# A change to a kernel

A Trainium2 kernel in raw Bass. Each change is traced through the code before it is run; then its result is given, and at the end why.

## The inputs

From the reference program:

~~~python
kernel_name = 'mk_adaln_ffn_d1_seqx_r8_f2ea4c'
~~~

The reference program's inputs, by name, type and shape:

~~~text
x: float32 [32, 32, 256]
itok_B_0_6: int32 [32]
L0_cond_W: float32 [256, 256]
L0_cond_A: float32 [8, 16, 256]
L0_cond_Bm: float32 [8, 256, 16]
L0_cond_scalings: float32 [8]
L0_ffn_w_gate: float32 [8, 256]
L0_ffn_w1: float32 [8, 704, 256]
L0_ffn_w2: float32 [8, 256, 704]
L0_ffn_w3: float32 [8, 704, 256]
~~~

## The kernel

This version passes the check below. Parts that the changes do not touch are left out, as marked.

~~~python
from contextlib import ExitStack
import concourse.bass as bass
from concourse import mybir
P = 128
TOKENS = 1024
DIM = 256
KC = DIM // P
HALF = 512
HALVES = TOKENS // HALF
BATCH, SEQ = 32, 32
ADAPTERS, RANK = 8, 16
EXPERTS = 8
HIDDEN = 704
FULL = HIDDEN // P
TAIL = HIDDEN - FULL * P
TILES = TOKENS // P
PAIRS = EXPERTS // 2
TOP = 2
ITEM_COLS = 2 * KC * P
TAILS_AT = FULL * ITEM_COLS
DOWN_AT = TAILS_AT + KC * 2 * TAIL
W_COLS = DOWN_AT + FULL * DIM
STACK_AT = W_COLS
HI_COLS = W_COLS + DIM
SLOT_COLS = HI_COLS + W_COLS
RING = 4
RING_SHIFT = 2
PIECES = [slice(0, 2 * ITEM_COLS), slice(2 * ITEM_COLS, DOWN_AT), slice(DOWN_AT, W_COLS)]
HI_PIECES = [PIECES[0], PIECES[1], slice(DOWN_AT, HI_COLS)]
RAW_LOADS = [16, 16, 48]
PK_A = 0
PK_W = PK_A + KC * P
PK_B = PK_W + KC * DIM
PK_G = PK_B + DIM
PK_S = PK_G + KC * EXPERTS
PK_COLS = PK_S + 1
SLOTS = (TOP * TOKENS + EXPERTS * (P - 1)) // P
STEPS = 3
ITEMS = SLOTS * STEPS
WIDTH = [4 * P, 4 * P, 3 * P]
UNITS = [2 * P, 2 * P, P + TAIL]
CHOICES = TOP * TILES
SELECTED = 1
GU_BANKS = 4
HBUFS = 3
WARM_UP = 11
DIRECT = 3
SENT = SLOTS - DIRECT
PER_WORD = 6
WORDS = (SLOTS + 1) // PER_WORD
BITS = 4
GATHERED = [(1, 4), (4, 6), (6, 10), (10, 14), (14, 18), (18, 21), (21, SLOTS), (SLOTS, SLOTS)]
SCATTERED = {4: (0, 2), 5: (2, 4), 6: (4, 5), 7: (5, 7)}
PACE = 42
SHARES_AT = ITEMS - 15
SHARES_BEHIND = 15
STAGED = 1
STAGED_LOW = 3
Q_IN = 128.0
LUT_MIN = -128.0
EXP_POLY = [1.2659316303564871e-11, 9.735014572243017e-09, 6.169693278934574e-06,
            0.0031588352285325527, 1.2130615711212158, 310.5437927246094, 39749.59375]
KEY_OFFSET = 8.0 * (1 - LUT_MIN / 2)
ROUND_SIGNED = 1.5 * 2.0 ** 23
ROUND_POSITIVE = 2.0 ** 23
ALU = mybir.AluOpType
ACT = mybir.ActivationFunctionType
# ... lines 68 to 70 left out
U16 = mybir.dt.uint16
I32 = mybir.dt.int32
U32 = mybir.dt.uint32
AX_X = mybir.AxisListType.X
def moe_kernel(nc, x_dram, pack_dram, idx_dram, w_dram, wtail_dram, comb_dram, out_dram):
    c_dram = nc.dram_tensor("cond_rows", (TOKENS, DIM), F32, kind="Internal").ap()
    y_dram = nc.dram_tensor("expert_rows", (TOP * TOKENS + SLOTS * P, DIM), F32, kind="Internal").ap()
    share_dram = nc.dram_tensor("shares", (P * TOP * TILES, 1), F32, kind="Internal").ap()
    with ExitStack() as ctx:
        def sb(name, shape, dt=F32):
            return ctx.enter_context(nc.sbuf_tensor(name, shape, dt))
        def ps(name):
            return ctx.enter_context(nc.psum_tensor(name, [P, HALF], F32))
        def sem(name):
            return ctx.enter_context(nc.semaphore(name))
        zeros = sb("zeros", [P, P], F32R)
        ident = sb("ident", [P, P])
        before = sb("before", [P, P], F16)
# ... lines 89 to 109 left out
        slot_f = sb("slot_f", [1, SLOTS + 1])
        slot_w = sb("slot_w", [1, SLOTS + 1])
        words_f = sb("words_f", [1, WORDS])
        words = sb("words", [1, WORDS], I32)
        digits = sb("digits", [1, SLOTS + 1])
        pos = sb("pos", [P, CHOICES], U16)
        row_of = sb("row_of", [P, CHOICES], U16)
        slot_of = sb("slot_of", [P, CHOICES], U16)
        hot_r = sb("hot_r", [P, P, CHOICES], F16)
        hot_s = sb("hot_s", [P, SLOTS + 1, CHOICES], F16)
        tok_s = sb("tok_s", [P, SLOTS + 1, CHOICES], F16)
        src_i = sb("src_i", [P, SLOTS + 1], U32)
        dst_a = sb("dst_a", [P, SLOTS + 1])
# ... lines 123 to 134 left out
        rows = sb("rows", [P, SLOTS, DIM])
# ... lines 136 to 142 left out
        raw = sb("raw", [P, HI_COLS])
        stage = rows[:, SLOTS - HI_COLS // DIM:, :].rearrange("p s d -> p (s d)")
        with ExitStack() as early:
            def sb_early(name, shape, dt=F32):
                return early.enter_context(nc.sbuf_tensor(name, shape, dt))
            x = sb_early("x", [P, KC, TOKENS])
            x_hi = sb_early("x_hi", [P, KC, TOKENS], F32R)
            x_lo = sb_early("x_lo", [P, KC, TOKENS], F32R)
            pack = sb_early("pack", [P, PK_COLS])
            pk_hi = sb_early("pk_hi", [P, PK_G], F32R)
            pk_lo = sb_early("pk_lo", [P, PK_G], F32R)
            xa = [sb_early(f"xa{i}", [P, HALF]) for i in range(HALVES)]
            xa_hi = [sb_early(f"xa_hi{i}", [P, HALF], F32R) for i in range(HALVES)]
            xa_lo = [sb_early(f"xa_lo{i}", [P, HALF], F32R) for i in range(HALVES)]
            w_t = sb_early("w_t", [P, KC, KC, P])
            b_t = sb_early("b_t", [P, KC, P])
            c_rows = sb_early("c_rows", [P, TILES, DIM])
            g_both = sb_early("g_both", [P, KC + 1, P], F32R)
            logits = sb_early("logits", [P, TOKENS])
        with ExitStack() as under:
            at_low = ((STAGED_LOW + RING_SHIFT) % RING) * SLOT_COLS + HI_COLS
            under.enter_context(nc.sbuf_tensor("under_raw_low", [P, at_low], F32))
            raw_low = under.enter_context(nc.sbuf_tensor("raw_low", [P, W_COLS], F32))
        w_all = sb("w_all", [P, RING * SLOT_COLS], F32R)
# ... lines 167 to 179 left out
        ya = ps("ya")
# ... lines 181 to 187 left out
        zeros_ready = sem("zeros_ready")
# ... lines 189 to 206 left out
        c_out = sem("c_out")
# ... lines 208 to 212 left out
        picks_ready = sem("picks_ready")
        src_done = sem("src_done")
        src_ready = sem("src_ready")
        dst_done = sem("dst_done")
        dst_ready = sem("dst_ready")
        slots_ready = sem("slots_ready")
        rows_in = [sem(f"rows_in{s}") for s in range(SLOTS)]
        whi_ready = sem("whi_ready")
        stage_in = [sem(f"stage_in{k}") for k in range(len(PIECES))]
        raw_low_in = [sem(f"raw_low_in{k}") for k in range(len(PIECES))]
        raw_free = [sem(f"raw_free{k}") for k in range(len(PIECES) - 1)]
        w_ready = sem("w_ready")
        whi_step = sem("whi_step")
# ... lines 226 to 252 left out
        def tok_of(h):
            return slice(h * HALF, (h + 1) * HALF)
        def as_f32(ap):
            return ap.bitcast(F32)
        def ring_at(e):
            return ((e + RING_SHIFT) % RING) * SLOT_COLS
        def hi_part(e, cols):
            return w_all[:, ring_at(e) + cols.start:ring_at(e) + cols.stop]
        def lo_part(e, cols):
            return w_all[:, ring_at(e) + HI_COLS + cols.start:ring_at(e) + HI_COLS + cols.stop]
        def stack_part(e, part):
            return w_all[part, ring_at(e) + STACK_AT:ring_at(e) + STACK_AT + DIM]
        def from_raw(e):
            return stage if e == STAGED else raw_low if e == STAGED_LOW else raw
        def raw_tail(e, part=slice(0, P)):
            return raw_low_tail[part, :] if e == STAGED_LOW else from_raw(e)[part, W_COLS:HI_COLS]
        def landed_of(e):
            return stage_in if e == STAGED else raw_low_in if e == STAGED_LOW else raw_in
        def in_raw_before(e):
            return 0 if e == STAGED + 1 else STAGED_LOW - 1 if e == STAGED_LOW + 1 else e - 1
        def turn_of(e):
            return 0 if e in (STAGED, STAGED_LOW) else e - (e > STAGED) - (e > STAGED_LOW)
        LOW_HALF = slice(0, TAIL)
        def step_of(i):
            return i // STEPS, i % STEPS
# ... lines 278 to 282 left out
        src_at, occ_at, second_at = 0, 256, 256 + SLOTS + 1
        block = ctx.enter_context(nc.Block())
        @block.sync
        def _(sp):
            for kc in range(KC):
                sp.dma_start(x[:, kc, 0:HALF], x_dram[:, kc, 0:HALF]).then_inc(x_in[kc], 16)
            sp.dma_start(x[:, :, HALF:], x_dram[:, :, HALF:]).then_inc(x_in[2], 16)
            def raw_weights(e):
                landed = landed_of(e)
                for k, cols in enumerate(PIECES):
                    if turn_of(e) and k < 2:
                        sp.wait_ge(raw_free[k], turn_of(e))
                    elif turn_of(e):
                        sp.wait_ge(w_ready, in_raw_before(e) + 1)
                    sp.dma_start(from_raw(e)[:, cols], w_dram[e, :, cols]).then_inc(landed[k], 16)
                for half in range(2):
                    sp.dma_start(raw_tail(e, slice(half * TAIL, (half + 1) * TAIL)),
                                 wtail_dram[e // 2, (e % 2) * TAIL:(e % 2 + 1) * TAIL, :]).then_inc(landed[2], 16)
            raw_weights(0)
            raw_weights(1)
            sp.wait_ge(xt_done, 1)
            sp.wait_ge(rows_in[1], 16)
            raw_weights(2)
            raw_weights(STAGED_LOW)
            sp.dma_start(y_dram[0:TOP * TOKENS, :].rearrange("(p r) (h d) -> p (r h) d", p=P, h=KC),
                         as_f32(zeros[:, :]).unsqueeze(1).broadcast_to(
                             [P, TOP * TILES * KC, P])).then_inc(rows_zeroed, 16)
            for e in range(4, EXPERTS):
                raw_weights(e)
            sp.wait_ge(w_ready, EXPERTS)
            sp.dma_start(x_back, x_dram[:, :, :]).then_inc(x_back_in, 16)
            sp.wait_ge(scattered, 16 * SENT)
            back = y_dram[0:TOP * TOKENS, :].rearrange("(k t p) d -> k p t d", k=TOP, p=P)
            for b in range(TILES // 2):
# ... lines 317 to 319 left out
            for b in range(KC * HALVES):
                sp.wait_ge(out_ready, b + 1)
                h, c = b // KC, b % KC
                sp.dma_start(out_dram[:, c, tok_of(h)], out_sb[:, c, tok_of(h)]).then_inc(out_stored, 16)
            sp.wait_ge(out_stored, 16 * KC * HALVES)
        @block.gpsimd
        def _(pool):
            nc.gpsimd.memset(as_f32(zeros[:, :]), 0.0).then_inc(zeros_ready, 1)
            nc.gpsimd.memset(as_f32(g_both[:, :, :]), 0.0).then_inc(zeros_ready, 1)
            nc.gpsimd.memset(ident[:, :], 0.0).then_inc(pool_step, 1)
            nc.gpsimd.memset(before[:, :], 1.0).then_inc(pool_step, 1)
            nc.gpsimd.memset(lower[:, :, :], float(P)).then_inc(pool_step, 1)
            nc.gpsimd.iota(adapter_i[:, :], [[0, 1]], base=0, channel_multiplier=1)
            pool.wait_ge(pool_step, 3)
            nc.gpsimd.affine_select(out=ident[:, :], in_=ident[:, :], compare_op=ALU.not_equal, fill=1.0, base=0,
                                    pattern=[[-1, P]], channel_multiplier=1).then_inc(consts_ready, 1)
# ... lines 336 to 356 left out
            nc.gpsimd.iota(slot_no[:, :, :], [[1, SLOTS + 1], [0, EXPERTS]], base=0, channel_multiplier=0,
                           allow_small_or_imprecise_dtypes=True).then_inc(consts_ready, 1)
            def gather(s):
                nc.gpsimd.indirect_dma_start(
                    out=rows[:, s, :], out_offset=None, in_=c_dram[:, :],
                    in_offset=bass.IndirectOffsetOnAxis(ap=src_i[:, s:s + 1], axis=0)).then_inc(rows_in[s], 16)
            def low(e, k):
                cols = PIECES[k]
                return nc.gpsimd.tensor_tensor(lo_part(e, cols), from_raw(e)[:, cols], as_f32(hi_part(e, cols)),
                                               ALU.subtract)
            def gathered_beside(e, k):
                return range(GATHERED[e][0] + k, GATHERED[e][1], len(PIECES))
            def tail_low(e):
                stack = stack_part(e, LOW_HALF)
                return nc.gpsimd.tensor_tensor(stack, raw_tail(e, LOW_HALF), as_f32(stack), ALU.subtract)
            pool.wait_ge(src_ready, 1)
            pool.wait_ge(c_stored, 16 * (TILES // 2))
            for s in range(*GATHERED[0]):
                gather(s)
            def scatter(s):
                pool.wait_ge(dst_ready, 1)
                pool.wait_ge(rows_zeroed, 16)
                pool.wait_ge(y_out, s + 1)
                nc.gpsimd.indirect_dma_start(
                    out=y_dram[:, :], out_offset=bass.IndirectOffsetOnAxis(ap=dst_i[:, s:s + 1], axis=0),
                    in_=rows[:, s, :], in_offset=None).then_inc(scattered, 16)
            def beside_piece(e, k):
                for s in gathered_beside(e, k):
                    gather(s)
                if e in SCATTERED and SCATTERED[e][0] + k < SCATTERED[e][1]:
                    scatter(SCATTERED[e][0] + k)
            pool.wait_ge(w_ready, 1)
            for e in (1, 2, 3):
                for k in range(len(PIECES)):
                    pool.wait_ge(whi_ready, len(PIECES) * e + k + 1)
                    ins = low(e, k)
                    if k < 2:
                        if from_raw(e) is raw:
                            ins.then_inc(raw_free[k], 1)
                        beside_piece(e, k)
                tail_low(e).then_inc(w_ready, 1)
                if e == STAGED:
                    pool.wait_ge(w_ready, e + 1)
                beside_piece(e, 2)
            steps = 0
            for e in range(RING, EXPERTS):
                pool.wait_ge(slots_ready, 1)
                last = nc.gpsimd.value_load(ends_i[0:1, e - RING:e - RING + 1], min_val=1, max_val=SLOTS)
                pool.wait_ge(down_done, last * STEPS)
                pool.sem_inc(ring_free, 1)
                pool.wait_ge(ring_free, e - RING + 1)
                def high(k):
                    pool.wait_ge(raw_in[k], RAW_LOADS[k] * (turn_of(e) + 1))
                    nc.gpsimd.tensor_copy(hi_part(e, HI_PIECES[k]), raw[:, HI_PIECES[k]]).then_inc(whi_step, 1)
                high(0)
                for k in range(len(PIECES)):
                    if k < 2:
                        high(k + 1)
                    steps += 1
                    pool.wait_ge(whi_step, steps)
                    ins = low(e, k)
                    if k < 2:
                        ins.then_inc(raw_free[k], 1)
                        beside_piece(e, k)
                tail_low(e).then_inc(w_ready, 1)
                beside_piece(e, 2)
            nc.gpsimd.iota(tokens, [[1, TOKENS]], base=0, channel_multiplier=0,
                           allow_small_or_imprecise_dtypes=True).then_inc(pool_step, 1)
            for s in range(SCATTERED[EXPERTS - 1][1], SENT):
                pool.wait_ge(hid_done, s + PACE)
                scatter(s)
                if s == SHARES_BEHIND:
# ... lines 429 to 440 left out
        def _(act):
# ... lines 442 to 445 left out
            def copy(out, in_):
                return nc.scalar.activation(out, in_, ACT.Copy)
            def expert_hi(e, k):
                act.wait_ge(landed_of(e)[k], RAW_LOADS[k] * (turn_of(e) + 1))
                if k == 2 and e == STAGED_LOW:
                    copy(hi_part(e, PIECES[k]), from_raw(e)[:, PIECES[k]])
                    copy(stack_part(e, slice(0, P)), raw_tail(e)).then_inc(whi_ready, 1)
                else:
                    copy(hi_part(e, HI_PIECES[k]), from_raw(e)[:, HI_PIECES[k]]).then_inc(whi_ready, 1)
            def c_copy(b):
                act.wait_ge(c_done, b + 1)
                copy(c_rows[:, 2 * b:2 * b + 2, :].rearrange("p t d -> p (t d)"), gu[b][:, :]).then_inc(c_out, 1)
                act.wait_ge(c_out, b + 1)
                act.dma_start(c_dram.rearrange("(t p) d -> p t d", p=P)[:, 2 * b:2 * b + 2, :],
                              c_rows[:, 2 * b:2 * b + 2, :]).then_inc(c_stored, 16)
# ... lines 461 to 505 left out
            def slot_hi(s):
                act.wait_ge(xt_done, s + 1)
                copy(xs_hi[s % 2][:, :], xt[:, 0:DIM]).then_inc(xs_hi_ready, 1)
            def hidden_hi(i):
                act.wait_ge(ht_done, i + 1)
                copy(h_hi[i % HBUFS][:, :], ht[i % 2][:, 0:2 * P]).then_inc(h_hi_ready, 1)
            def scale_first(b):
                act.wait_ge(y_in[b], 32)
                for t in (2 * b, 2 * b + 1):
                    nc.scalar.activation(y_back[:, 0, t, :], y_back[:, 0, t, :], ACT.Copy,
                                         scale=weight[:, t:t + 1]).then_inc(y1_scaled, 1)
            def direct_hi(s):
                act.wait_ge(down_done, STEPS * (s + 1))
                act.wait_ge(share_in, 16 * DIRECT)
                nc.scalar.activation(y_hi[:, s - SENT, :], ya[:, 0:DIM], ACT.Copy,
                                     scale=share[:, s - SENT:s - SENT + 1]).then_inc(y_hi_ready, 1)
            slot_hi(0)
            for i in range(ITEMS + 1):
# ... lines 524 to 527 left out
                    slot_hi(s + 1)
                if i >= 1:
                    hidden_hi(i - 1)
                if 3 <= i < 6:
                    expert_hi(2, i - 3)
                if 6 <= i < 9:
                    expert_hi(3, i - 6)
                if i == SHARES_AT + 4:
                    act.wait_ge(weight_ready, 1)
                    act.dma_start(share_dram.rearrange("(p j) o -> p (j o)", p=P), weight[:, :]).then_inc(share_out, 16)
                if j == 1 and SENT <= s - 1:
                    direct_hi(s - 1)
                if ITEMS - 4 <= i < ITEMS:
# ... lines 541 to 543 left out
        def _(dve):
            steps = [0]
            def chain(ins):
                steps[0] += 1
                ins.then_inc(dve_step, 1)
                dve.wait_ge(dve_step, steps[0])
            def beside(ins):
                steps[0] += 1
                ins.then_inc(dve_step, 1)
            def pk_lo_part(cols, count):
                dve.wait_ge(pk_hi_ready, count)
                nc.vector.tensor_tensor(pk_lo[:, cols], pack[:, cols], as_f32(pk_hi[:, cols]),
                                        ALU.subtract).then_inc(pk_lo_ready, 1)
            def x_lo_part(kc, tok, count):
                dve.wait_ge(x_hi_ready, count)
                nc.vector.tensor_tensor(x_lo[:, kc, tok], x[:, kc, tok], as_f32(x_hi[:, kc, tok]),
                                        ALU.subtract).then_inc(x_lo_ready, 1)
            nb = HALF // SEQ
            def mask_part(h):
                dve.wait_ge(xa_done, h + 1)
                nc.vector.tensor_tensor(
                    xa[h][:, :].rearrange("p (b s) -> p b s", s=SEQ),
                    ht[h][:, :].rearrange("p (b s) -> p b s", s=SEQ),
                    adapter_mask[:, h * nb:(h + 1) * nb].unsqueeze(2).broadcast_to([P, nb, SEQ]),
                    ALU.mult).then_inc(xa_masked, 1)
            def xa_lo_part(h):
                dve.wait_ge(xa_hi_ready, h + 1)
                nc.vector.tensor_tensor(xa_lo[h][:, :], xa[h][:, :], as_f32(xa_hi[h][:, :]),
                                        ALU.subtract).then_inc(xa_lo_ready, 1)
            def first_lo(half):
                cols = slice(half * ITEM_COLS, (half + 1) * ITEM_COLS)
                dve.wait_ge(whi_ready, 1)
                return nc.vector.tensor_tensor(lo_part(0, cols), raw[:, cols], as_f32(hi_part(0, cols)), ALU.subtract)
# ... lines 577 to 598 left out
            def full(i):
                return rt[:, i, :]
            def by_tile(ap):
                return ap.rearrange("p (t e) -> p t e", e=EXPERTS)
            def spread(i):
                return rs[:, i, :].unsqueeze(2).broadcast_to([P, TILES, EXPERTS])
# ... lines 605 to 630 left out
            chain(nc.vector.tensor_reduce(rs[:, total, :], by_tile(full(poly)), AX_X, ALU.add))
            dve.wait_ge(ranks_done, 1)
            chain(nc.vector.tensor_scalar(filled[:, :], xt[:, rank_cols:rank_cols + EXPERTS], 1.0 / P,
                                          (P - 1.0) / (2 * P), ALU.mult, ALU.add))
# ... lines 635 to 644 left out
            chain(nc.vector.tensor_tensor(masked[:, :, :], mask[:, :, :],
                                          full(other).unsqueeze(1).broadcast_to([P, TOP, TILES * EXPERTS]), ALU.mult))
            with nc.allow_low_precision(reason="positions are whole numbers below 2944"):
                chain(nc.vector.tensor_reduce(pos[:, :],
                                              masked[:, :, :].rearrange("p k (t e) -> p (k t) e", e=EXPERTS),
                                              AX_X, ALU.add))
            beside(nc.vector.tensor_scalar(slot_of[:, :], pos[:, :], 7, None, ALU.logical_shift_right))
            chain(nc.vector.tensor_scalar(row_of[:, :], pos[:, :], P - 1, None, ALU.bitwise_and))
            beside(nc.vector.tensor_tensor(hot_s[:, :, :], iota_s[:, :, :],
                                           slot_of[:, :].unsqueeze(1).broadcast_to([P, SLOTS + 1, CHOICES]),
                                           ALU.is_equal))
            chain(nc.vector.tensor_tensor(hot_r[:, :, :], iota_r[:, :, :],
                                          row_of[:, :].unsqueeze(1).broadcast_to([P, P, CHOICES]), ALU.is_equal))
# ... lines 658 to 663 left out
            beside(nc.vector.scalar_tensor_tensor(ends[:, :], filled[:, :], 1.0, filled[:, :], ALU.max, ALU.max))
            dve.wait_ge(dve_step, steps[0])
            chain(nc.vector.scalar_tensor_tensor(ends[:, :], base_of[:, :], 1.0 / P, ends[:, :], ALU.mult, ALU.add))
            beside(nc.vector.tensor_copy(ends_i[:, :], ends[:, :]))
# ... lines 668 to 670 left out
            chain(nc.vector.tensor_reduce(slot_f[:, :], at_slot[:, :, :], AX_X, ALU.add))
            dve.wait_ge(src_done, 1)
            nc.vector.tensor_copy(src_i[:, :], ht[1][:, src_at:src_at + SLOTS + 1]).then_inc(src_ready, 1)
            chain(nc.vector.tensor_scalar(slot_f[:, :], slot_f[:, :], 1.0, float(EXPERTS), ALU.add, ALU.min))
            chain(nc.vector.tensor_tensor(slot_w[:, :], slot_f[:, :], digits[:, :], ALU.mult))
            chain(nc.vector.tensor_reduce(words_f[:, :], slot_w[:, :].rearrange("p (w i) -> p w i", i=PER_WORD),
                                          AX_X, ALU.add))
            nc.vector.tensor_copy(words[:, :], words_f[:, :]).then_inc(slots_ready, 1)
            def destinations():
                dve.wait_ge(dst_done, 1)
                dve.wait_ge(src_ready, 1)
                beside(nc.vector.scalar_tensor_tensor(dst_a[:, :], ya[:, second_at:second_at + SLOTS + 1],
                                                      float(TOKENS), src_i[:, :], ALU.mult, ALU.add))
                chain(nc.vector.scalar_tensor_tensor(dst_b[:, :], ya[:, occ_at:occ_at + SLOTS + 1], 1.0,
                                                     spare_row[:, :], ALU.subtract, ALU.mult))
                nc.vector.tensor_tensor(dst_i[:, :], dst_a[:, :], dst_b[:, :], ALU.subtract).then_inc(dst_ready, 1)
                beside(nc.vector.tensor_tensor(place[:, :], src_i[:, SENT:SLOTS], dst_b[:, SENT:SLOTS], ALU.subtract))
                beside(nc.vector.tensor_scalar(share_at[:, 0, :], src_i[:, SENT:SLOTS], P - 1, 4,
                                               ALU.bitwise_and, ALU.logical_shift_left))
                chain(nc.vector.tensor_scalar(share_at[:, 1, :], src_i[:, SENT:SLOTS], 7, None,
                                              ALU.logical_shift_right))
                chain(nc.vector.tensor_tensor(share_at[:, 1, :], share_at[:, 1, :], share_at[:, 0, :], ALU.add))
                nc.vector.scalar_tensor_tensor(share_at[:, 2, :], ya[:, second_at + SENT:second_at + SLOTS],
                                               float(TILES), share_at[:, 1, :],
                                               ALU.mult, ALU.add).then_inc(share_at_ready, 1)
            def expert_lo(k):
                cols = PIECES[k]
                dve.wait_ge(whi_ready, k + 1)
                return nc.vector.tensor_tensor(lo_part(0, cols), raw[:, cols], as_f32(hi_part(0, cols)), ALU.subtract)
            def expert_tail_lo():
                stack = stack_part(0, LOW_HALF)
                return nc.vector.tensor_tensor(stack, raw_tail(0, LOW_HALF), as_f32(stack), ALU.subtract)
            def slot_lo(s):
                dve.wait_ge(xs_hi_ready, s + 1)
                nc.vector.tensor_tensor(xs_lo[s % 2][:, :], xt[:, 0:DIM],
                                        as_f32(xs_hi[s % 2][:, :]), ALU.subtract).then_inc(xs_lo_ready, 1)
            def hidden(i):
                s, j = step_of(i)
                dve.wait_ge(silu_done, i + 1)
                bank = gu[i % GU_BANKS]
                if j < 2:
                    nc.vector.tensor_tensor(hid[i % HBUFS][:, :].rearrange("p (a b) -> p a b", b=P),
                                            bank[:, :].rearrange("p (a k b) -> p a k b", k=2, b=P)[:, :, 1, :],
                                            sg[i % 2][:, :].rearrange("p (a b) -> p a b", b=P),
                                            ALU.mult).then_inc(hid_done, 1)
                else:
                    nc.vector.tensor_tensor(hid[i % HBUFS][:, 0:P], bank[:, P:2 * P], sg[i % 2][:, 0:P], ALU.mult)
                    nc.vector.tensor_tensor(
                        hid[i % HBUFS][:, P:2 * P].rearrange("p (a b) -> p a b", b=TAIL),
                        bank[:, 2 * P + TAIL:3 * P].unsqueeze(1).broadcast_to([P, 2, TAIL]),
                        sg[i % 2][:, P:P + TAIL].unsqueeze(1).broadcast_to([P, 2, TAIL]),
                        ALU.mult).then_inc(hid_done, 1)
            def hidden_lo(i):
                dve.wait_ge(h_hi_ready, i + 1)
                nc.vector.tensor_tensor(h_lo[i % HBUFS][:, :], ht[i % 2][:, 0:2 * P], as_f32(h_hi[i % HBUFS][:, :]),
                                        ALU.subtract).then_inc(h_lo_ready, 1)
            def slot_out(s):
                if s < SENT:
                    dve.wait_ge(down_done, STEPS * (s + 1))
                    nc.vector.tensor_copy(rows[:, s, :], ya[:, 0:DIM]).then_inc(y_out, 1)
                else:
                    dve.wait_ge(y_hi_ready, s - SENT + 1)
                    nc.vector.scalar_tensor_tensor(y_lo[:, s - SENT, :], ya[:, 0:DIM],
                                                   share[:, s - SENT:s - SENT + 1], as_f32(y_hi[:, s - SENT, :]),
                                                   ALU.mult, ALU.subtract).then_inc(y_out, 1)
            def mix(b):
                for t in (2 * b, 2 * b + 1):
                    dve.wait_ge(y1_scaled, t + 1)
                    nc.vector.scalar_tensor_tensor(y_back[:, 1, t, :], y_back[:, 1, t, :],
                                                   weight[:, TILES + t:TILES + t + 1], y_back[:, 0, t, :],
                                                   ALU.mult, ALU.add).then_inc(mixed, 1)
# ... lines 742 to 757 left out
                    chain(nc.vector.tensor_tensor(weight_sum[:, :], weight[:, 0:TILES], weight[:, TILES:], ALU.add))
                    chain(nc.vector.reciprocal(rs[:, total, :], weight_sum[:, :]))
                if part == 3:
                    nc.vector.tensor_tensor(by_choice, by_choice,
                                            rs[:, total, :].unsqueeze(1).broadcast_to([P, TOP, TILES]),
                                            ALU.mult).then_inc(weight_ready, 1)
            expert_lo(1).then_inc(raw_free[1], 1)
            slot_lo(0)
            destinations()
            expert_lo(2)
            expert_tail_lo().then_inc(w_ready, 1)
            for i in range(ITEMS + 2):
                s, j = step_of(i)
                if i < ITEMS:
                    hidden(i)
                if j == 1 and s + 1 < SLOTS:
                    slot_lo(s + 1)
                if 1 <= i <= ITEMS:
                    hidden_lo(i - 1)
                if i >= 4 and j == 1:
                    slot_out(s - 1)
                if SHARES_AT <= i < SHARES_AT + 4:
                    weights_of_choices(i - SHARES_AT)
                if ITEMS - 4 <= i < ITEMS:
                    if i == ITEMS - 4:
                        dve.wait_ge(weight_ready, 1)
                    mix(i - (ITEMS - 4))
            dve.wait_ge(x_back_in, 16)
            for b in range(KC * HALVES):
                h, c = b // KC, b % KC
                dve.wait_ge(joined, b + 1)
                nc.vector.tensor_tensor(out_sb[:, c, tok_of(h)], gu[b][:, :], x_back[:, c, tok_of(h)],
                                        ALU.add).then_inc(out_ready, 1)
        @block.tensor
        def _(pe):
            wide_zeros = zeros[:, :].unsqueeze(1).broadcast_to([P, HALF // P, P])
            pe.wait_ge(zeros_ready, 1)
            for _ in range(WARM_UP):
                nc.tensor.matmul(ya[:, :], zeros[:, :], wide_zeros, start=True, stop=True)
            def small(at, width, kc_step, kc):
                cols = slice(at + kc * kc_step, at + kc * kc_step + width)
                return pk_hi[:, cols], pk_lo[:, cols]
# ... lines 800 to 810 left out
            def adapters_lo(h):
                tok = tok_of(h)
                for kc in range(KC):
                    pe.wait_ge(x_lo_ready, kc + 1 if h == 0 else KC + 1)
                    last = nc.tensor.matmul(ht[h][:, :], small(PK_A, P, P, kc)[0], x_lo[:, kc, tok],
                                            start=False, stop=kc == KC - 1)
                last.then_inc(xa_done, 1)
# ... lines 818 to 839 left out
            def base(t):
                tok = slice(t * P, (t + 1) * P)
                for kc in range(KC):
                    w_h, w_l = small(PK_W, DIM, DIM, kc)
                    for n, (v, w) in enumerate(((x_hi, w_h), (x_hi, w_l), (x_lo, w_h))):
                        nc.tensor.matmul(c_bank[t], v[:, kc, tok], w, start=t % 2 == 0 and kc == n == 0, stop=False,
                                         skip_group_check=True)
# ... lines 847 to 854 left out
            def logits_of_x(h):
                for kc in range(KC):
                    for n, v in enumerate((x_hi, x_lo)):
                        nc.tensor.matmul(logits_at[h], g_both[:, kc, :], v[:, kc, tok_of(h)],
                                         start=kc == n == 0, stop=False)
            def logits_of_xa(h):
                nc.tensor.matmul(logits_at[h], g_both[:, KC, :], xa_hi[h][:, :], start=False, stop=False)
                return nc.tensor.matmul(logits_at[h], g_both[:, KC, :], xa_lo[h][:, :], start=False, stop=True)
            def turn_logits(h):
                pe.wait_ge(logits_out, h + 1)
                for t in range(h * TILES // HALVES, (h + 1) * TILES // HALVES):
                    last = nc.tensor.transpose(turned_logits[:, 2 * EXPERTS * t:2 * EXPERTS * (t + 1)],
                                               logits[0:2 * EXPERTS, t * P:(t + 1) * P],
                                               ident[0:2 * EXPERTS, 0:2 * EXPERTS])
                return last
# ... lines 870 to 883 left out
            def conditioned(b):
                for t in (2 * b, 2 * b + 1):
                    base(t)
                for t in (2 * b, 2 * b + 1):
                    last = low_rank(t)
                last.then_inc(c_done, 1)
# ... lines 890 to 913 left out
            for kc in range(KC):
                for t in range(TILES):
                    pe.wait_ge(c_out, t // 2 + 1)
                    last = nc.tensor.matmul(xt[:, kc * P:(kc + 1) * P], c_rows[:, t, kc * P:(kc + 1) * P],
                                            picks[:, t, :], start=t == 0, stop=t == TILES - 1)
            last.then_inc(xt_done, 1)
            for j in range(CHOICES):
                nc.tensor.matmul(ya[:, occ_at:occ_at + SLOTS + 1], hot_r[:, :, j], hot_s[:, :, j],
                                 start=j == 0, stop=j == CHOICES - 1, skip_group_check=True)
            for j in range(TILES, CHOICES):
                last = nc.tensor.matmul(ya[:, second_at:second_at + SLOTS + 1], hot_r[:, :, j], hot_s[:, :, j],
                                        start=False, stop=j == CHOICES - 1, skip_group_check=True)
            last.then_inc(dst_done, 1)
            def turn_slot(s):
                pe.wait_ge(rows_in[s], 16)
                for kc in range(KC):
                    last = nc.tensor.transpose(xt[:, kc * P:(kc + 1) * P], rows[:, s, kc * P:(kc + 1) * P], ident[:, :])
                last.then_inc(xt_done, 1)
            def moving(at, offset, count):
                cols = w_all[:, bass.ds(at + offset, count * 2 * P)]
                return cols.rearrange("p (a b) -> p a b", b=2 * P)[:, :, 0:P]
            def gate_up(i, at):
                s, j = step_of(i)
                if j == 0:
                    pe.wait_ge(xs_hi_ready, s + 1)
                if i < GU_BANKS:
                    pe.wait_ge(c_out, i + 1)
                out = gu[i % GU_BANKS][:, 0:WIDTH[j]]
                n = WIDTH[j] // P
                first = j * 2 * ITEM_COLS
                stay_hi, stay_lo = xs_hi[s % 2], xs_lo[s % 2]
                for kc in range(KC):
                    for part in (HI_COLS, 0):
                        nc.tensor.matmul(out, stay_hi[:, kc * P:(kc + 1) * P], moving(at, part + first + kc * P, n),
                                         start=kc == 0 and part == HI_COLS, stop=False)
                if j == 2 and s + 1 < SLOTS:
                    at_of[s + 1] = slot_code(s + 1)
                if j == 0:
                    pe.wait_ge(xs_lo_ready, s + 1)
                for kc in range(KC):
                    last = nc.tensor.matmul(out, stay_lo[:, kc * P:(kc + 1) * P], moving(at, first + kc * P, n),
                                            start=False, stop=kc == KC - 1)
                last.then_inc(gu_done, 1)
            def turn_hidden(i):
                pe.wait_ge(hid_done, i + 1)
                for q in range(2):
                    last = nc.tensor.transpose(ht[i % 2][:, q * P:(q + 1) * P], hid[i % HBUFS][:, q * P:(q + 1) * P],
                                               ident[:, :])
                last.then_inc(ht_done, 1)
# ... lines 963 to 979 left out
                        w_h = w_all[:, bass.ds(at + cols, DIM)]
                        w_l = w_all[:, bass.ds(at + HI_COLS + cols, DIM)]
                        nc.tensor.matmul(out, stay_hi, w_l, start=j == q == 0, stop=False)
                        nc.tensor.matmul(out, stay_hi, w_h, start=False, stop=False)
                        last = nc.tensor.matmul(out, stay_lo, w_h, start=False, stop=False)
                last.then_inc(down_done, 1)
            def load_words():
                pe.wait_ge(slots_ready, 1)
                return [nc.tensor.value_load(words[0:1, w:w + 1], min_val=0, max_val=(1 << (BITS * PER_WORD)) - 1)
                        for w in range(WORDS)]
            def slot_code(s):
                code = pe.snap((word[s // PER_WORD] >> (BITS * (s % PER_WORD))) & ((1 << BITS) - 1))
                return code, pe.snap(((code + (RING_SHIFT - 1)) & (RING - 1)) * SLOT_COLS)
            def join(b, l, first=False, last=False):
                h, c = b // KC, b % KC
                for part in (y_lo, y_hi):
                    ins = nc.tensor.matmul(gu[b][:, :], part[:, l, c * P:(c + 1) * P], hot_out[:, l, tok_of(h)],
                                           start=first and part is y_lo, stop=last and part is y_hi,
                                           skip_group_check=True)
                return ins
            def turn_sent(t):
                pe.wait_ge(mixed, t + 1)
                for c in range(KC):
                    b = t // (TILES // HALVES) * KC + c
                    at = t % (TILES // HALVES) * P
                    nc.tensor.matmul(gu[b][:, at:at + P], y_back[:, 1, t, c * P:(c + 1) * P], ident[:, :],
                                     is_transpose=True, start=False, stop=False, skip_group_check=True)
            word = load_words()
            at_of = {0: (1, ring_at(0))}
            for i in range(ITEMS + 2):
                s, j = step_of(i)
                if i < ITEMS:
                    if i < 2:
                        pe.wait_ge(raw_free[i], 1)
                    gate_up(i, at_of[s][1])
                if j == 1 and s + 1 < SLOTS:
                    turn_slot(s + 1)
                if i == ITEMS:
                    pe.wait_ge(places_ready, DIRECT)
                    pe.wait_ge(y_out, SENT + 1)
                    for b in range(1, KC * HALVES):
                        join(b, 0, first=True)
                if 1 <= i <= ITEMS:
                    turn_hidden(i - 1)
                if j == 2 and s + 1 < SLOTS:
                    pe.wait_ge(w_ready, at_of[s + 1][0])
                if i == ITEMS + 1:
                    join(0, 0, first=True)
# ... lines 1028 to 1030 left out
                if i >= 2:
                    if i == 2:
                        pe.wait_ge(w_ready, 1)
                    down(i - 2, at_of[(i - 2) // STEPS][1])
            for t in range(TILES):
                turn_sent(t)
            pe.wait_ge(y_out, SLOTS)
            for b in range(KC * HALVES):
                join(b, DIRECT - 1, last=True).then_inc(joined, 1)
def kernel(**inputs):
    import numpy as np
    import concourse.bacc as bacc
    from concourse.bass_utils import run_bass_kernel_spmd
    def chunked(a):
        return a.reshape(KC, P, *a.shape[1:]).swapaxes(0, 1)
# ... lines 1046 to 1052 left out
        scal], axis=1)
# ... lines 1054 to 1071 left out
    args = [nc.dram_tensor(k, v.shape, mybir.dt.from_np(v.dtype), kind="ExternalInput").ap()
            for k, v in arrays.items()]
    comb_dram = nc.dram_tensor("combine_t", (EXPERTS, TOKENS), F32, kind="Internal").ap()
    out = nc.dram_tensor("out_t", (P, KC, TOKENS), F32, kind="ExternalOutput").ap()
# ... lines 1076 to 1079 left out
~~~

## The check

Each version is built for the chip and then run in the instruction-level simulator with its race detector on. The run must end, and the outputs must be finite and agree with the reference within bounds. A version can fail by a data race, a semaphore race, a deadlock, NaN or inf, wrong values, a read of memory that it has not written, or a refusal by the build. The simulator fills memory that was never written with NaN and refuses most reads of bytes that still belong to an earlier tile.

## Change 1, to the kernel above

~~~diff
--- before.py
+++ after.py
@@ -49,10 +49,12 @@
 PER_WORD = 6
 WORDS = (SLOTS + 1) // PER_WORD
 BITS = 4
-GATHERED = [(1, 4), (4, 6), (6, 10), (10, 14), (14, 18), (18, 21), (21, SLOTS), (SLOTS, SLOTS)]
+GATHERED = 3
+EARLY_TILES = 2
+LOADED = [(GATHERED + 1, 6), (6, 10), (10, 14), (14, SLOTS)]
 SCATTERED = {4: (0, 2), 5: (2, 4), 6: (4, 5), 7: (5, 7)}
 PACE = 42
-SHARES_AT = ITEMS - 15
+SHARES_AT = ITEMS - 19
 SHARES_BEHIND = 15
 STAGED = 1
 STAGED_LOW = 3
@@ -74,6 +76,7 @@
 AX_X = mybir.AxisListType.X
 def moe_kernel(nc, x_dram, pack_dram, idx_dram, w_dram, wtail_dram, comb_dram, out_dram):
     c_dram = nc.dram_tensor("cond_rows", (TOKENS, DIM), F32, kind="Internal").ap()
+    xs_dram = nc.dram_tensor("slot_rows", (SLOTS * P, DIM), F32, kind="Internal").ap()
     y_dram = nc.dram_tensor("expert_rows", (TOP * TOKENS + SLOTS * P, DIM), F32, kind="Internal").ap()
     share_dram = nc.dram_tensor("shares", (P * TOP * TILES, 1), F32, kind="Internal").ap()
     with ExitStack() as ctx:
@@ -113,6 +116,7 @@
         words = sb("words", [1, WORDS], I32)
         digits = sb("digits", [1, SLOTS + 1])
         pos = sb("pos", [P, CHOICES], U16)
+        pos_i = sb("pos_i", [P, CHOICES], U32)
         row_of = sb("row_of", [P, CHOICES], U16)
         slot_of = sb("slot_of", [P, CHOICES], U16)
         hot_r = sb("hot_r", [P, P, CHOICES], F16)
@@ -152,11 +156,11 @@
             pk_hi = sb_early("pk_hi", [P, PK_G], F32R)
             pk_lo = sb_early("pk_lo", [P, PK_G], F32R)
             xa = [sb_early(f"xa{i}", [P, HALF]) for i in range(HALVES)]
-            xa_hi = [sb_early(f"xa_hi{i}", [P, HALF], F32R) for i in range(HALVES)]
-            xa_lo = [sb_early(f"xa_lo{i}", [P, HALF], F32R) for i in range(HALVES)]
             w_t = sb_early("w_t", [P, KC, KC, P])
             b_t = sb_early("b_t", [P, KC, P])
             c_rows = sb_early("c_rows", [P, TILES, DIM])
+            xa_hi = [sb_early(f"xa_hi{i}", [P, HALF], F32R) for i in range(HALVES)]
+            xa_lo = [sb_early(f"xa_lo{i}", [P, HALF], F32R) for i in range(HALVES)]
             g_both = sb_early("g_both", [P, KC + 1, P], F32R)
             logits = sb_early("logits", [P, TOKENS])
         with ExitStack() as under:
@@ -216,7 +220,11 @@
         dst_done = sem("dst_done")
         dst_ready = sem("dst_ready")
         slots_ready = sem("slots_ready")
-        rows_in = [sem(f"rows_in{s}") for s in range(SLOTS)]
+        pos_ready = sem("pos_ready")
+        slots_zeroed = sem("slots_zeroed")
+        c_sent = sem("c_sent")
+        rows_in = [sem(f"rows_in{s}") for s in range(GATHERED + 1)]
+        loaded = [sem(f"loaded{g}") for g in range(len(LOADED))]
         whi_ready = sem("whi_ready")
         stage_in = [sem(f"stage_in{k}") for k in range(len(PIECES))]
         raw_low_in = [sem(f"raw_low_in{k}") for k in range(len(PIECES))]
@@ -299,11 +307,24 @@
                     sp.dma_start(raw_tail(e, slice(half * TAIL, (half + 1) * TAIL)),
                                  wtail_dram[e // 2, (e % 2) * TAIL:(e % 2 + 1) * TAIL, :]).then_inc(landed[2], 16)
             raw_weights(0)
+            sp.wait_ge(zeros_ready, 1)
+            sp.dma_start(xs_dram[LOADED[0][0] * P:, :].rearrange("(p r) (h d) -> p (r h) d", p=P, h=KC),
+                         as_f32(zeros[:, :]).unsqueeze(1).broadcast_to(
+                             [P, (SLOTS - LOADED[0][0]) * KC, P])).then_inc(slots_zeroed, 16)
             raw_weights(1)
             sp.wait_ge(xt_done, 1)
             sp.wait_ge(rows_in[1], 16)
             raw_weights(2)
             raw_weights(STAGED_LOW)
+            def slot_rows(g):
+                first, stop = LOADED[g]
+                sp.dma_start(rows[:, first:stop, :],
+                             xs_dram[first * P:stop * P, :].rearrange("(s p) d -> p s d", p=P)).then_inc(loaded[g], 16)
+            sp.wait_ge(c_sent, 16 * CHOICES)
+            slot_rows(0)
+            sp.wait_ge(w_ready, STAGED + 1)
+            for g in range(1, len(LOADED)):
+                slot_rows(g)
             sp.dma_start(y_dram[0:TOP * TOKENS, :].rearrange("(p r) (h d) -> p (r h) d", p=P, h=KC),
                          as_f32(zeros[:, :]).unsqueeze(1).broadcast_to(
                              [P, TOP * TILES * KC, P])).then_inc(rows_zeroed, 16)
@@ -364,15 +385,26 @@
                 cols = PIECES[k]
                 return nc.gpsimd.tensor_tensor(lo_part(e, cols), from_raw(e)[:, cols], as_f32(hi_part(e, cols)),
                                                ALU.subtract)
-            def gathered_beside(e, k):
-                return range(GATHERED[e][0] + k, GATHERED[e][1], len(PIECES))
             def tail_low(e):
                 stack = stack_part(e, LOW_HALF)
                 return nc.gpsimd.tensor_tensor(stack, raw_tail(e, LOW_HALF), as_f32(stack), ALU.subtract)
+            def send(t):
+                pool.wait_ge(c_out, t // 2 + 1)
+                for k in range(TOP):
+                    j = k * TILES + t
+                    nc.gpsimd.indirect_dma_start(
+                        out=xs_dram[:, :], out_offset=bass.IndirectOffsetOnAxis(ap=pos_i[:, j:j + 1], axis=0),
+                        in_=c_rows[:, t, :], in_offset=None).then_inc(c_sent, 16)
+            pool.wait_ge(pos_ready, 1)
+            pool.wait_ge(slots_zeroed, 16)
+            for t in range(EARLY_TILES):
+                send(t)
             pool.wait_ge(src_ready, 1)
             pool.wait_ge(c_stored, 16 * (TILES // 2))
-            for s in range(*GATHERED[0]):
+            for s in range(1, GATHERED + 1):
                 gather(s)
+            for t in range(EARLY_TILES, TILES):
+                send(t)
             def scatter(s):
                 pool.wait_ge(dst_ready, 1)
                 pool.wait_ge(rows_zeroed, 16)
@@ -381,23 +413,16 @@
                     out=y_dram[:, :], out_offset=bass.IndirectOffsetOnAxis(ap=dst_i[:, s:s + 1], axis=0),
                     in_=rows[:, s, :], in_offset=None).then_inc(scattered, 16)
             def beside_piece(e, k):
-                for s in gathered_beside(e, k):
-                    gather(s)
                 if e in SCATTERED and SCATTERED[e][0] + k < SCATTERED[e][1]:
                     scatter(SCATTERED[e][0] + k)
-            pool.wait_ge(w_ready, 1)
-            for e in (1, 2, 3):
+            pool.wait_ge(w_ready, 2)
+            for e in (2, 3):
                 for k in range(len(PIECES)):
                     pool.wait_ge(whi_ready, len(PIECES) * e + k + 1)
                     ins = low(e, k)
-                    if k < 2:
-                        if from_raw(e) is raw:
-                            ins.then_inc(raw_free[k], 1)
-                        beside_piece(e, k)
+                    if k < 2 and from_raw(e) is raw:
+                        ins.then_inc(raw_free[k], 1)
                 tail_low(e).then_inc(w_ready, 1)
-                if e == STAGED:
-                    pool.wait_ge(w_ready, e + 1)
-                beside_piece(e, 2)
             steps = 0
             for e in range(RING, EXPERTS):
                 pool.wait_ge(slots_ready, 1)
@@ -531,6 +556,8 @@
                 if 3 <= i < 6:
                     expert_hi(2, i - 3)
                 if 6 <= i < 9:
+                    if i == 7:
+                        act.wait_ge(c_sent, 16 * CHOICES)
                     expert_hi(3, i - 6)
                 if i == SHARES_AT + 4:
                     act.wait_ge(weight_ready, 1)
@@ -648,6 +675,7 @@
                 chain(nc.vector.tensor_reduce(pos[:, :],
                                               masked[:, :, :].rearrange("p k (t e) -> p (k t) e", e=EXPERTS),
                                               AX_X, ALU.add))
+            nc.vector.tensor_copy(pos_i[:, :], pos[:, :]).then_inc(pos_ready, 1)
             beside(nc.vector.tensor_scalar(slot_of[:, :], pos[:, :], 7, None, ALU.logical_shift_right))
             chain(nc.vector.tensor_scalar(row_of[:, :], pos[:, :], P - 1, None, ALU.bitwise_and))
             beside(nc.vector.tensor_tensor(hot_s[:, :, :], iota_s[:, :, :],
@@ -693,13 +721,14 @@
                 nc.vector.scalar_tensor_tensor(share_at[:, 2, :], ya[:, second_at + SENT:second_at + SLOTS],
                                                float(TILES), share_at[:, 1, :],
                                                ALU.mult, ALU.add).then_inc(share_at_ready, 1)
-            def expert_lo(k):
+            def expert_lo(e, k):
                 cols = PIECES[k]
-                dve.wait_ge(whi_ready, k + 1)
-                return nc.vector.tensor_tensor(lo_part(0, cols), raw[:, cols], as_f32(hi_part(0, cols)), ALU.subtract)
-            def expert_tail_lo():
-                stack = stack_part(0, LOW_HALF)
-                return nc.vector.tensor_tensor(stack, raw_tail(0, LOW_HALF), as_f32(stack), ALU.subtract)
+                dve.wait_ge(whi_ready, len(PIECES) * e + k + 1)
+                return nc.vector.tensor_tensor(lo_part(e, cols), from_raw(e)[:, cols], as_f32(hi_part(e, cols)),
+                                               ALU.subtract)
+            def expert_tail_lo(e):
+                stack = stack_part(e, LOW_HALF)
+                return nc.vector.tensor_tensor(stack, raw_tail(e, LOW_HALF), as_f32(stack), ALU.subtract)
             def slot_lo(s):
                 dve.wait_ge(xs_hi_ready, s + 1)
                 nc.vector.tensor_tensor(xs_lo[s % 2][:, :], xt[:, 0:DIM],
@@ -761,19 +790,25 @@
                     nc.vector.tensor_tensor(by_choice, by_choice,
                                             rs[:, total, :].unsqueeze(1).broadcast_to([P, TOP, TILES]),
                                             ALU.mult).then_inc(weight_ready, 1)
-            expert_lo(1).then_inc(raw_free[1], 1)
+            expert_lo(0, 1).then_inc(raw_free[1], 1)
             slot_lo(0)
-            destinations()
-            expert_lo(2)
-            expert_tail_lo().then_inc(w_ready, 1)
+            expert_lo(0, 2)
+            expert_tail_lo(0).then_inc(w_ready, 1)
+            expert_lo(1, 0)
             for i in range(ITEMS + 2):
                 s, j = step_of(i)
                 if i < ITEMS:
                     hidden(i)
+                if i == 0:
+                    expert_lo(1, 1)
+                    destinations()
                 if j == 1 and s + 1 < SLOTS:
                     slot_lo(s + 1)
                 if 1 <= i <= ITEMS:
                     hidden_lo(i - 1)
+                if i == 2:
+                    expert_lo(1, 2)
+                    expert_tail_lo(1).then_inc(w_ready, 1)
                 if i >= 4 and j == 1:
                     slot_out(s - 1)
                 if SHARES_AT <= i < SHARES_AT + 4:
@@ -917,15 +952,20 @@
                     last = nc.tensor.matmul(xt[:, kc * P:(kc + 1) * P], c_rows[:, t, kc * P:(kc + 1) * P],
                                             picks[:, t, :], start=t == 0, stop=t == TILES - 1)
             last.then_inc(xt_done, 1)
-            for j in range(CHOICES):
-                nc.tensor.matmul(ya[:, occ_at:occ_at + SLOTS + 1], hot_r[:, :, j], hot_s[:, :, j],
-                                 start=j == 0, stop=j == CHOICES - 1, skip_group_check=True)
-            for j in range(TILES, CHOICES):
-                last = nc.tensor.matmul(ya[:, second_at:second_at + SLOTS + 1], hot_r[:, :, j], hot_s[:, :, j],
-                                        start=False, stop=j == CHOICES - 1, skip_group_check=True)
-            last.then_inc(dst_done, 1)
+            def where_rows_belong():
+                for j in range(CHOICES):
+                    nc.tensor.matmul(ya[:, occ_at:occ_at + SLOTS + 1], hot_r[:, :, j], hot_s[:, :, j],
+                                     start=j == 0, stop=j == CHOICES - 1, skip_group_check=True)
+                for j in range(TILES, CHOICES):
+                    last = nc.tensor.matmul(ya[:, second_at:second_at + SLOTS + 1], hot_r[:, :, j], hot_s[:, :, j],
+                                            start=False, stop=j == CHOICES - 1, skip_group_check=True)
+                last.then_inc(dst_done, 1)
             def turn_slot(s):
-                pe.wait_ge(rows_in[s], 16)
+                if s <= GATHERED:
+                    pe.wait_ge(rows_in[s], 16)
+                for g, (first, _) in enumerate(LOADED):
+                    if s == first:
+                        pe.wait_ge(loaded[g], 16)
                 for kc in range(KC):
                     last = nc.tensor.transpose(xt[:, kc * P:(kc + 1) * P], rows[:, s, kc * P:(kc + 1) * P], ident[:, :])
                 last.then_inc(xt_done, 1)
@@ -946,6 +986,8 @@
                     for part in (HI_COLS, 0):
                         nc.tensor.matmul(out, stay_hi[:, kc * P:(kc + 1) * P], moving(at, part + first + kc * P, n),
                                          start=kc == 0 and part == HI_COLS, stop=False)
+                if j == 1 and (s == 0 or (s + 1) % PER_WORD == 0) and s + 1 < SLOTS:
+                    word[(s + 1) // PER_WORD] = load_word((s + 1) // PER_WORD)
                 if j == 2 and s + 1 < SLOTS:
                     at_of[s + 1] = slot_code(s + 1)
                 if j == 0:
@@ -983,10 +1025,10 @@
                         nc.tensor.matmul(out, stay_hi, w_h, start=False, stop=False)
                         last = nc.tensor.matmul(out, stay_lo, w_h, start=False, stop=False)
                 last.then_inc(down_done, 1)
-            def load_words():
-                pe.wait_ge(slots_ready, 1)
-                return [nc.tensor.value_load(words[0:1, w:w + 1], min_val=0, max_val=(1 << (BITS * PER_WORD)) - 1)
-                        for w in range(WORDS)]
+            def load_word(w):
+                if w == 0:
+                    pe.wait_ge(slots_ready, 1)
+                return nc.tensor.value_load(words[0:1, w:w + 1], min_val=0, max_val=(1 << (BITS * PER_WORD)) - 1)
             def slot_code(s):
                 code = pe.snap((word[s // PER_WORD] >> (BITS * (s % PER_WORD))) & ((1 << BITS) - 1))
                 return code, pe.snap(((code + (RING_SHIFT - 1)) & (RING - 1)) * SLOT_COLS)
@@ -1004,7 +1046,7 @@
                     at = t % (TILES // HALVES) * P
                     nc.tensor.matmul(gu[b][:, at:at + P], y_back[:, 1, t, c * P:(c + 1) * P], ident[:, :],
                                      is_transpose=True, start=False, stop=False, skip_group_check=True)
-            word = load_words()
+            word = {}
             at_of = {0: (1, ring_at(0))}
             for i in range(ITEMS + 2):
                 s, j = step_of(i)
@@ -1012,6 +1054,8 @@
                     if i < 2:
                         pe.wait_ge(raw_free[i], 1)
                     gate_up(i, at_of[s][1])
+                if i == 0:
+                    where_rows_belong()
                 if j == 1 and s + 1 < SLOTS:
                     turn_slot(s + 1)
                 if i == ITEMS:
~~~

### Trace

1. Hunks in order.
 - Constants: GATHERED becomes 3; EARLY_TILES and LOADED are new; SHARES_AT moves from ITEMS-15 to ITEMS-19.
 - New DRAM `xs_dram` and new SBUF `pos_i`.
 - Early layout: `xa_hi` and `xa_lo` move from before `w_t` to after `c_rows`.
 - Semaphores: `pos_ready`, `slots_zeroed`, `c_sent` and `loaded` are new; `rows_in` shrinks to 4.
 - SP: zeroes part of `xs_dram` and later loads `rows` in groups.
 - Pool: `send(t)` scatters `c_rows`; gathers are only slots 1 to 3; expert 1's low work leaves Pool, and its first `w_ready` wait is for 2.
 - ACT: waits for `c_sent` at i == 7.
 - DVE: writes `pos_i`, does the low parts of experts 0 and 1, and runs `destinations()` at i == 0.
 - PE: `where_rows_belong()` runs after gate_up(0); words are loaded one at a time; `turn_slot` waits on `rows_in` or `loaded`.

2. Sizes. SLOTS = 3064 // 128 = 23, ITEMS = 69, SENT = 20, WORDS = 4. LOADED = (4,6), (6,10), (10,14), (14,23). ITEM_COLS = 512, DOWN_AT = 2816, W_COLS = 4096, HI_COLS = 4352, SLOT_COLS = 8448 (33792 bytes). `stage` is rows 6 to 22.

3. `xs_dram` zeroing. It covers rows 512 to 2943, 2432 rows, which is 19 per partition times 2 halves = 38 blocks of 128, matching the source count. Pool waits `slots_zeroed` 16 before any send, so each zero precedes its overwrite. Slots 0 to 3 are not zeroed, but `slot_rows` reads from row 512 on. No unwritten row is loaded.

4. Sends. There are 8 tiles times 2 choices = 16 DMAs, each +16, and the waiters ask for 256, the full total, so no partial count meets the wait. `pos_i` is U32, written by DVE before `pos_ready`. Each send waits `c_out` at t // 2 + 1, so its source rows have been written by then.

5. Group loads. `slot_rows(0)` writes rows 4 and 5, outside `stage`. Groups 1 to 3 write rows 6 to 22, which alias `stage`. They wait `w_ready` 2. That value comes from `expert_tail_lo(1)` on DVE, after its reads of stage pieces 0, 1 and 2; each piece also waited for ACT's `whi_ready`. The wait closes the aliasing. PE waits at s = 4, 6, 10, 14; the slots in between belong to the same load.

6. `ya`. Does down(0) overwrite what `destinations()` reads, now that `w_ready` 1 comes before it? At PE i = 2, `turn_hidden(1)` waits `hid_done` 2, and DVE's hidden(1) follows `destinations()` on a strict FIFO engine. down(0) follows `turn_hidden(1)`. Some of `down` is left out, but this wait suffices. `dst_done`, for which DVE waits there, comes after gate_up(0), which needs nothing from DVE later than `slot_lo(0)`; there is no cycle.

7. Who still reads `c_rows`, and what lies over it? Early tensors start at the base that `under_raw_low` and `w_all` reuse. Bytes per partition: x, x_hi, x_lo take 3 × 8192 = 24576; pack 4164 gives 28740; pk_hi and pk_lo (4096 each) give 36932; xa 2 × 2048 gives 41028; w_t 2048 gives 43076; b_t 1024 gives 44100. `c_rows` is 8192, at 44100 to 52292. Alignment padding could only shift this upward by some bytes.

8. Ring places. Expert 2 has bytes 0 to 33792, expert 3 has 33792 to 67584, expert 0 follows and expert 1 is last. So `c_rows` lies in expert 3's place. Expert 3's high piece 0 is 33792 to 37888, clear of it. High piece 1 is 37888 to 45056, which overlaps; ACT's `act.wait_ge(c_sent, 16 * CHOICES)` at i == 7 precedes that piece and piece 2. That covers the high side.

9. `raw_low`. `at_low` = 8448 + 4352 = 12800 columns = 51200 bytes, so `raw_low` occupies 51200 to 67584. Its piece 0 is 51200 to 55296. `c_rows[:, 7, :]` is at 44100 + 7168 = 51268 to 52292, wholly inside that piece; the last part of tile 6 also touches it if padding is small. Thus the DMA in `raw_weights(STAGED_LOW)` overwrites bytes that `send(7)` reads.

10. Is the load ordered after the sends? SP runs `sp.wait_ge(xt_done, 1)`, `sp.wait_ge(rows_in[1], 16)`, then `raw_weights(2)` and `raw_weights(STAGED_LOW)`. turn_of(3) = 0, so expert 3 adds no wait. turn_of(2) = 1, so expert 2 adds `raw_free` 1 and 1, and `w_ready` 1. `sp.wait_ge(c_sent, 16 * CHOICES)` stands only after both.
 - `xt_done` covers PE's reads of `c_rows`.
 - `rows_in[1]` covers the stores through `c_stored`, as the gather waited for them. On Pool that gather stands before sends 2 to 7.
 - `raw_free` and `w_ready` 1 come from DVE's work on expert 0, whose printed waits are on `whi_ready` and `xs_hi_ready`. The only other `c_sent` waiter is ACT at i == 7.
 None of these says that `send(7)` was issued, still less completed. The Trainium skill's DMA page states that DMAs are not ordered by queue or engine and that only the full completion count says they have finished. Nothing orders this read and this write.

11. The earlier placement put `c_rows` at 52292 to 60484, also under `raw_low`, but its readers were PE and the stores, which `xt_done` and `rows_in[1]` cover. The new readers are the sends, and they lack such a wait. Pool's `low(3, 0)` writes the same bytes from 51200 after `whi_ready` 10, which ACT gives at i = 6, one trip before its `c_sent` wait. That is a second write with no completed-send wait.

12. Remaining places. PE loads word 0 during gate_up(1) before `slot_code(1)` at i = 2; word 1 at s = 5 before slot 6; words 2 and 3 at s = 11 and 17. Each is before its use. The ACT wait needs sends that Pool issues before waiting on `w_ready` 2, so it cannot deadlock. Whether ACT places expert 1's high parts early enough is left out. `weights_of_choices` is partly left out as well; its four parts run at i = 50 to 53 and ACT's store waits at 54.

13. Weighing. Deadlock, refusal and uninitialised reads find no support in the printed lines. The overlap in steps 9 to 11 is a matter of addresses and missing waits, and it exists on every run, whatever the values turn out to be. If timing favoured the sends the numbers could be right, but the race detector should still report the pair. The forecast is a data race between the late sends of `c_rows` and the load of `raw_low`.

Verdict before the run: it fails with a data race (chance of passing: 10 in 100).

### Result

The version read memory that it had not written, or went out of bounds.

~~~text
RuntimeError: Attempt to read data for sbuf tensor c_rows (id: 84) accessed memory that's potentially conflicting with
  - raw_low (line 169, 
~~~

## Trying a fix

Steps 9 and 10 found this: `c_rows` is what `send(t)` still reads, and `raw_low` is what `raw_weights(STAGED_LOW)` fills before SP's `c_sent` wait. The message is cut after line 169. Moving that wait ahead of the load also orders `low(3, 0)`, through `raw_low_in` and `whi_ready`.

~~~diff
--- before.py
+++ after.py
@@ -316,4 +316,5 @@
             sp.wait_ge(rows_in[1], 16)
             raw_weights(2)
+            sp.wait_ge(c_sent, 16 * CHOICES)
             raw_weights(STAGED_LOW)
             def slot_rows(g):
@@ -321,5 +322,4 @@
                 sp.dma_start(rows[:, first:stop, :],
                              xs_dram[first * P:stop * P, :].rearrange("(s p) d -> p s d", p=P)).then_inc(loaded[g], 16)
-            sp.wait_ge(c_sent, 16 * CHOICES)
             slot_rows(0)
             sp.wait_ge(w_ready, STAGED + 1)
~~~

All 16 sends must complete, giving `c_sent` 256, before any byte of `raw_low` is loaded. Pool issues them without needing expert 3's weights or `w_ready`, so the moved wait closes no cycle, and `slot_rows(0)` still stands behind it. The count is unchanged. The remaining risk is a second fault hidden by the first, in the reordered `ya` work or in left-out lines about expert 1's high parts; a pass is the likelier result. Chance of passing: 82 in 100.

The patched version passed the check.

The run confirms that the moved wait clears the refusal and that the check finds no second fault; the patched version was not run on a chip. It cures the fault by real ordering. It gives up the overlap of expert 3's whole load with the sends, although only piece 0 shares bytes with `c_rows`. ACT's later `act.wait_ge(c_sent, 16 * CHOICES)` is now redundant, since `expert_hi(3, 0)` already waits for that load; no run removed it.

## Why change 1 failed

The rule comes from the check's behaviour: a tensor's bytes may not be overwritten by another tensor while a read of them is still to come, so the overwriter must be ordered after the read of every DMA that reads them. Before the change, `xt_done` and `rows_in[1]` covered PE's reads and the `c_dram` stores, and those were all the late readers there were.

The result could be wrong on a chip too: weights could be scattered as token rows.

The trace in hindsight. Steps 9 and 10 reached the real cause. Step 13 went wrong in turning it into an outcome: "the race detector should still report the pair". It assumed that the race detector would speak first. It set aside deadlock, refusal and uninitialised reads, and did not weigh a read of bytes that belong to another tensor, which falls under the same outcome as an unwritten read.

Step 9 also hedged without need with "if padding is small": tile 6 spans 50244 to 51268, so it overlaps the load by 68 bytes without padding, and upward padding would only enlarge this.

Step 11 counted `low(3, 0)` as a second write with no completed-send wait. In the patched version it stands behind the same moved wait, because `whi_ready` 10 follows the landed load.

To carry over. When a change adds a late DMA reader to a tensor that shares bytes with a later buffer, add up both address ranges and require each write to the shared bytes to be ordered after that reader's read, for example after its full count, by its own wait or through another engine's. If the overwriter can land first, this simulator may refuse the read by ownership rather than report a race.
